# A change to a kernel

A Trainium2 kernel in raw Bass for eight cores. Each change is traced through the code before it is run; then its result is given, and at the end why.

## The inputs

From the reference program:

~~~python
kernel_name = 'mk_seq_postln_d1_jaxref_1024_683f3a'
def setup_inputs(seed: int = 0):
    np.random.seed(seed)
    _w = jnp.asarray
    def _L0_attn_setup():
        import jax, jax.numpy as jnp
        import numpy as np
        DIM = 1024
        NUM_HEADS = 16
        NUM_KV_HEADS = 2
        HEAD_DIM = DIM // NUM_HEADS
        REPEATS = NUM_HEADS // NUM_KV_HEADS
        WINDOW = 256
        HALF = WINDOW // 2
        BATCH, SEQ = (2, 2048)
        key = jax.random.key(seed)
        ks = jax.random.split(key, 9)
        sc = 1.0 / np.sqrt(DIM)
        return {'x': jax.random.normal(ks[0], (BATCH, SEQ, DIM), jnp.float32), 'Wq': jax.random.normal(ks[1], (DIM, NUM_HEADS * HEAD_DIM), jnp.float32) * sc, 'bq': jax.random.normal(ks[2], (NUM_HEADS * HEAD_DIM,), jnp.float32) * 0.01, 'Wk': jax.random.normal(ks[3], (DIM, NUM_KV_HEADS * HEAD_DIM), jnp.float32) * sc, 'bk': jax.random.normal(ks[4], (NUM_KV_HEADS * HEAD_DIM,), jnp.float32) * 0.01, 'Wv': jax.random.normal(ks[5], (DIM, NUM_KV_HEADS * HEAD_DIM), jnp.float32) * sc, 'bv': jax.random.normal(ks[6], (NUM_KV_HEADS * HEAD_DIM,), jnp.float32) * 0.01, 'Wo': jax.random.normal(ks[7], (DIM, DIM), jnp.float32) * sc, 'bo': jax.random.normal(ks[8], (DIM,), jnp.float32) * 0.01}
    _L0_attn_in = _L0_attn_setup()
    def _L0_ffn_setup():
        import jax, jax.numpy as jnp
        import numpy as np
        DIM = 1024
        def _reference_tuple_inner(x, W_r, W_k, W_v, mu_r, mu_k):
            B, T, C = x.shape
            x_prev = jnp.concatenate([jnp.zeros((B, 1, C), x.dtype), x[:, :-1, :]], axis=1)
            xr = mu_r * x + (1.0 - mu_r) * x_prev
            xk = mu_k * x + (1.0 - mu_k) * x_prev
            r = jax.nn.sigmoid(jnp.einsum('btc,dc->btd', xr, W_r))
            k = jnp.einsum('btc,dc->btd', xk, W_k)
            k_act = jnp.square(jax.nn.relu(k))
            out = r * jnp.einsum('btc,dc->btd', k_act, W_v)
            new_state = x[:, -1, :]
            return (out, new_state)
        key = jax.random.key(seed)
        ks = jax.random.split(key, 6)
        B, T, C = (8, 2048, DIM)
        x = jax.random.normal(ks[0], (B, T, C), dtype=jnp.float32)
        s = 1.0 / np.sqrt(C)
        W_r = jax.random.uniform(ks[1], (C, C), jnp.float32, -s, s)
        W_k = jax.random.uniform(ks[2], (C, C), jnp.float32, -s, s)
        W_v = jax.random.uniform(ks[3], (C, C), jnp.float32, -s, s)
        mu_r = jax.random.uniform(ks[4], (C,), jnp.float32)
        mu_k = jax.random.uniform(ks[5], (C,), jnp.float32)
        return {'x': x, 'W_r': W_r, 'W_k': W_k, 'W_v': W_v, 'mu_r': mu_r, 'mu_k': mu_k}
    _L0_ffn_in = _L0_ffn_setup()
    _d = {
        "L0_attn_x": _L0_attn_in["x"],
        "L0_attn_Wq": _L0_attn_in["Wq"],
        "L0_attn_bq": _L0_attn_in["bq"],
        "L0_attn_Wk": _L0_attn_in["Wk"],
        "L0_attn_bk": _L0_attn_in["bk"],
        "L0_attn_Wv": _L0_attn_in["Wv"],
        "L0_attn_bv": _L0_attn_in["bv"],
        "L0_attn_Wo": _L0_attn_in["Wo"],
        "L0_attn_bo": _L0_attn_in["bo"],
        "L0_ffn_W_r": _L0_ffn_in["W_r"],
        "L0_ffn_W_k": _L0_ffn_in["W_k"],
        "L0_ffn_W_v": _L0_ffn_in["W_v"],
        "L0_ffn_mu_r": _L0_ffn_in["mu_r"],
        "L0_ffn_mu_k": _L0_ffn_in["mu_k"],
    }
    _x0 = _d["L0_attn_x"]
    _d["L0_attn_x"] = jax.random.normal(jax.random.fold_in(jax.random.key(seed), 1), (4, 4096, 1024), dtype=_x0.dtype)
    del _x0
    return _d
~~~

## The kernel

This version passes the check below. Parts that the changes do not touch are left out, as marked.

~~~python
import numpy as np
import concourse.bass as bass
import concourse.mybir as mybir
from concourse.bass_utils import run_bass_kernel_spmd
from contextlib import ExitStack
F32 = mybir.dt.float32
BF16 = mybir.dt.bfloat16
AF = mybir.ActivationFunctionType
ALU = mybir.AluOpType
D = 1024
KC = 8
B_ = 4
S = 4096
T = 2048
NT = 16
NR = NT + 1
# ... lines 17 to 22 stand in the diff
HSTEP = 16
NSTEP = 8 * NT + 1
HROW = 2
NH = 4
F0 = 58
BIG = 1.0e30
def pos(t, i):
    n = 8 * t + i
    return n + (n >= HSTEP)
def step(n):
    if n == HSTEP:
        return None
    return divmod(n - (n > HSTEP), 8)
def row_tile(a):
    return a if a < HROW else a - 1
def q_group(t):
    return 0 if t < 2 else 1 + (t - 2) // 4
def key_group(t):
# ... lines 41 to 50 stand in the diff
AV_AT = {}
for _n, _t, _h in AV:
    AV_AT.setdefault(_n, []).append((_t, _h))
def row_last_av(a):
    return AV_INDEX[(None, 0)] if a == HROW else AV_INDEX[(row_tile(a), 1)]
def row_first_av(a):
    return AV_INDEX[(None, 0)] if a == HROW else AV_INDEX[(row_tile(a), 0)]
def plan_units():
    units, slots = [], {}
    def put(n, u):
        slots.setdefault(n, []).append(len(units))
        units.append(u)
    fixed = {}
    for a in range(NR):
        for b in range(2):
            fixed[o_slot(a) + b] = ("o", a, b)
    early = [("q", 0, dc) for dc in range(2, 8)] + [("K", 1, 0), ("V", 0, 0), ("V", 1, 0)]
    early += [("q", 1, dc) for dc in range(8)]
    for g in range(2, 5):
        early += [("K", g, 0), ("V", g, 0)] + [("q", g, dc) for dc in range(8)]
# ... lines 71 to 75 left out
    put(-1, ("K", 0, 0))
# ... lines 77 to 79 left out
    while early or ffn:
        if n in fixed:
            put(n, fixed[n])
        elif n < F0:
# ... lines 84 to 89 left out
            put(n, ffn.pop(0))
        n += 1
    assert not early
    return units, slots, n
UNITS, SLOT, NUNIT = plan_units()
# ... lines 95 to 101 stand in the diff
    DVE_COUNT.append((DVE_COUNT[-1] if DVE_COUNT else 0) + (_u[0] not in BY_ACT))
def slot_of(u):
    return UNIT_SLOT[INDEX[u]]
def mix_slot(h):
    return (52, 83, 115, 143)[h]
def mix_plan():
    at = {}
    for h in range(NH):
        ops = [("d", h, 0), ("d", h, 1)] + [("xk", h, c) for c in range(8)] + [("xr", h, c) for c in range(8)]
        rate = 2
        for k, op in enumerate(ops):
            at.setdefault(mix_slot(h) + k // rate, []).append(op)
        at.setdefault(mix_slot(h) + 18 // rate, []).append(("prev", h, 0))
    return at
MIX = mix_plan()
def y_slot(a):
    n = o_slot(a) + 5
    t = row_tile(a)
    if a > HROW and t % 4 == 0 and t:
        n = max(n, mix_slot(t // 4 - 1) + 10)
    if a > HROW and t % 4 == 1 and t > 4:
        n = max(n, mix_slot(t // 4 - 1) + 11)
    return n
def build_nc():
    nc = bass.Bass("TRN2", target_bir_lowering=False)
    st = ExitStack()
    def dram(name, shape, kind="ExternalInput"):
        return nc.dram_tensor(name, shape, F32, kind=kind)
    def sb(name, shape, dt=BF16):
        return st.enter_context(nc.sbuf_tensor(name, shape, dt))
    def sem(name):
        return st.enter_context(nc.semaphore(name))
    xt_in = [dram("xt%d" % g, [4, 128, 2 * XW[g]]) for g in range(5)]
    xres = dram("xres", [NR * 128, D])
    wq_in = dram("wq", [8, 128, D])
    wk_in = dram("wk", [128, D])
    wv_in = dram("wv", [128, D])
    wo_in = dram("wo", [KC, 128, D])
    wr_in = dram("wr", [KC, 128, D])
    wkf_in = dram("wkf", [KC, 128, D])
# ... lines 142 to 149 stand in the diff
    early = sb("early", [128, 4104])
    w16o = sb("w16o", [128, KC, D])
    w16r = sb("w16r", [128, KC, D])
    w16kf = sb("w16kf", [128, KC, D])
# ... lines 154 to 160 stand in the diff
    qh = sb("qh", [128, 64])
    ph = sb("ph", [128, 384])
    pth = sb("pth", [128, 3, 128])
    ao = sb("ao", [128, 2, 8, 128])
    zx = sb("zx", [128, 2, D], F32)
    yT = sb("yT", [128, KC, 528])
    krelu = sb("krelu", [128, 2, 512])
    zb = sb("zb", [128, 2, D], F32)
# ... lines 169 to 177 stand in the diff
    shal = sb("shal", [128, 2], F32)
    st1 = sb("st1", [128, 2, 12], F32)
# ... lines 180 to 186 stand in the diff
    w16k = early[:, 0:1024].rearrange("p (a b) -> p a b", b=128)
    w16v = early[:, 1024:2048].rearrange("p (a b) -> p a b", b=128)
    q0 = early[:, 2048:2048 + 8 * 257].rearrange("p (a b) -> p a b", b=257)
    dif = early[:, 0:4096].rearrange("p (a b) -> p a b", b=512)
    xk = bufx[:, 1, :].rearrange("p (a b) -> p a b", b=512)
# ... lines 192 to 198 stand in the diff
    d_wk, d_wv, d_wo = sem("d_wk"), sem("d_wv"), sem("d_wo")
    d_wr, d_wkf, d_wvf = sem("d_wr"), sem("d_wkf"), sem("d_wvf")
    d_wq = [sem("d_wq%d" % j) for j in range(8)]
    d_x0 = [sem("d_x0%d" % j) for j in range(4)]
    d_xt = [None] + [sem("d_xt%d" % g) for g in range(1, 5)]
# ... lines 204 to 224 stand in the diff
                e.wait_ge(s_ex, n - 1)
            if n == HSTEP:
                e.wait_ge(s_qh, 1)
                for g in range(2):
                    mm = e.matmul(psc[64 * g:64 * g + 64, 2 * (n % 2), 0:KB], qh[64 * g:64 * g + 64, :],
                                  k16[64 * g:64 * g + 64, 0:KB], start=True, stop=False,
                                  tile_position=(64 * g, 64 * g), skip_group_check=True)
                for g in range(2):
                    mm = masked(n, 0, g, g, 1)
                mm.then_inc(s_qk, 1)
                return
            t, i = step(n)
            if i == 0:
                e.wait_ge(s_ea, ACT_COUNT[INDEX[("K", key_group(t), 0)]])
            if t in (0, 2, 6, 10, 14):
                e.wait_ge(s_ea, ACT_COUNT[INDEX[("q", q_group(t), i)]])
            for x in range(2):
                for g in range(2):
                    s = g ^ x
                    lo = 128 * t + 64 * x
                    if t < 2:
                        q = q0[64 * g:64 * g + 64, i, 1 + lo:65 + lo]
                    else:
                        q = qy[64 * g:64 * g + 64, t, i, 64 * x:64 * x + 64]
                    mm = e.matmul(psc[64 * s:64 * s + 64, 2 * (n % 2) + x, 0:KB], q,
                                  k16[64 * g:64 * g + 64, 64 + lo:64 + lo + KB],
                                  start=True, stop=False, tile_position=(64 * g, 64 * s),
                                  skip_group_check=True)
            for x in range(2):
                for g in range(2):
                    mm = masked(n, x, g, g ^ x, 0)
            mm.then_inc(s_qk, 1)
        def unit(u):
            kind, a, b = UNITS[u]
            bank = u % 2
            if u >= 2:
                if UNITS[u - 2][0] in BY_ACT:
# ... lines 262 to 278 stand in the diff
                for kc in range(KC):
                    mm = e.matmul(pm[:, bank, 0:QHI[a] - QLO[a]],
                                  bufq[:, b, 128 * kc:128 * kc + 128],
                                  xt(a, kc, QLO[a], QHI[a]),
                                  start=(kc == 0), stop=(kc == KC - 1))
            elif kind == "o":
# ... lines 285 to 288 left out
                for kc in range(KC):
                    mm = e.matmul(pm[:, bank, :], ao[:, a % 2, kc, :], w16o[:, kc, 512 * b:512 * b + 512],
                                  start=(kc == 0), stop=(kc == KC - 1))
            elif kind == "k":
                if a == 0 and b == 0:
                    e.wait_ge(d_wkf, 128)
                for kc in range(KC):
                    if b == 0:
                        e.wait_ge(s_mix, 16 * a + kc + 1)
                    mm = e.matmul(pm[:, bank, :], w16kf[:, kc, 128 * b:128 * b + 128], xk[:, kc, :],
                                  start=(kc == 0), stop=(kc == KC - 1))
            elif kind == "r":
# ... lines 301 to 305 left out
                for kc in range(KC):
                    mm = e.matmul(pm[:, bank, :], xr[:, kc, 128 * t:128 * t + 128],
                                  w16r[:, kc, 512 * b:512 * b + 512],
                                  start=(kc == 0), stop=(kc == KC - 1))
            else:
                h, t = divmod(a, 4)
                if t == 0 and b == 0:
                    e.wait_ge(s_ka, 8 * h + 8)
                if a == 0 and b == 0:
                    e.wait_ge(d_wvf, 128)
                for kc in range(KC):
                    mm = e.matmul(pm[:, bank, :], kact[:, kc, 128 * t:128 * t + 128],
# ... lines 318 to 344 stand in the diff
                                  tile_position=(64 * x, 64 * g), skip_group_check=True)
# ... lines 346 to 352 stand in the diff
                             pth[:, 1 + k, 64 * g:64 * g + 64:8],
                             start=(k == 0), stop=False,
                             tile_position=(0, 64 * g), skip_group_check=True)
            for g in range(2):
                mm = e.matmul(po[64 * g:64 * g + 64, 0, 0:8], v16[64:128, 0, 64 * g:64 * g + 64],
                              pth[64:128, 0, 64 * g:64 * g + 64:8],
                              start=False, stop=True,
                              tile_position=(64, 64 * g), skip_group_check=True)
            mm.then_inc(s_av, 1)
        for u in SLOT[-1]:
            unit(u)
        e.wait_ge(d_mask, 16)
        e.wait_ge(d_ident, 16)
        scores(0)
        for n in range(NSLOT):
            if n + 1 < NSTEP:
# ... lines 369 to 374 stand in the diff
                else:
                    values(t, half)
    def scalar(e):
        e.add_instruction(mybir.InstLoadActFuncSet(
            name=nc.get_next_instruction_name(), act_func_set_id=0, ins=[], outs=[]))
        def exps(n):
            if n == HSTEP:
                e.wait_ge(s_mx, n + 1)
                e.activation(ph[:, 64:384], psc[:, 2 * (n % 2), 0:KB], AF.Exp,
                             bias=nmax[:, n % 4, 0:1],
# ... lines 385 to 392 stand in the diff
                                 bias=nmax[:, n % 4, x:x + 1],
                                 accum_out=sall[:, t % 2, 2 * i + x:2 * i + x + 1])
            a.then_inc(s_ex, 1)
        def evac(u):
            kind, a, b = UNITS[u]
            if kind not in BY_ACT:
# ... lines 399 to 422 stand in the diff
                        e.wait_ge(d_cols, 16)
                    e.activation(q0[:, b, :], src[:, 0:257], AF.Identity,
                                 bias=bq_s[:, b:b + 1]).then_inc(s_ea, 1)
                else:
                    w = QHI[a]
                    t0 = 2 + 4 * (a - 1)
                    e.activation(qy[:, t0:t0 + w // 128, b, :],
                                 src[:, 0:w].rearrange("p (t c) -> p t c", c=128),
                                 AF.Identity, bias=bq_s[:, b:b + 1]).then_inc(s_ea, 1)
            elif kind == "k":
                e.activation(krelu[:, b % 2, :], src, AF.Relu).then_inc(s_ea, 1)
            else:
                if a == 0 and b == 0:
                    e.wait_ge(s_mm, INDEX[("q", 4, 7)] + 1)
                if a >= 2 and b == 0:
                    e.wait_ge(s_ed, DVE_COUNT[INDEX[("v", a - 2, 1)]])
                e.activation(th[a % 2][:, 512 * b:512 * b + 512], src, AF.Tanh,
                             scale=0.5).then_inc(s_ea, 1)
        def square(h, dc):
            e.wait_ge(s_ea, ACT_COUNT[INDEX[("k", h, dc)]])
            if h >= 1 and dc == 0:
                e.wait_ge(s_mm, INDEX[("v", 4 * h - 1, 1)] + 1)
            if h == 0 and dc == 0:
                e.wait_ge(s_mm, INDEX[("q", 4, 7)] + 1)
            e.activation(kact[:, dc, :], krelu[:, dc % 2, :], AF.Square).then_inc(s_ka, 1)
        def ao_out(t, half):
            k = AV_INDEX[(t, half)]
            e.wait_ge(s_av, k + 1)
# ... lines 451 to 469 stand in the diff
            for t, half in AV_AT.get(n - 1, ()):
                ao_out(t, half)
            if n < NSTEP:
                exps(n)
            for u in SLOT.get(n - 1, ()):
                if UNITS[u][0] == "k":
                    square(UNITS[u][1], UNITS[u][2])
            for a in range(NR):
                if n == o_slot(a) + 2:
                    e.wait_ge(s_ed, DVE_COUNT[INDEX[("o", a, 1)]])
                    e.activation(y_place(a), zx[:, a % 2, :], AF.Square,
                                 accum_out=st1[:, a % 2, 2:3]).then_inc(s_sq1, 1)
                if n == o_slot(a) + 4:
                    e.wait_ge(s_ln1, a + 1)
                    e.activation(y_place(a), zx[:, a % 2, :], AF.Identity, scale=st1[:, a % 2, 8:9],
                                 bias=st1[:, a % 2, 9:10]).then_inc(s_y, 1)
            for r in range(NT):
                if n == slot_of(("v", r, 1)) + 1:
                    e.wait_ge(s_z2, r + 1)
                    e.activation(junk[:, :], zb[:, r % 2, :], AF.Square,
                                 accum_out=st2[:, r % 2, 2:3]).then_inc(s_sq2, 1)
                if n == slot_of(("v", r, 1)) + 3:
                    e.wait_ge(s_ln2, r + 1)
                    e.activation(zb[:, r % 2, :], zb[:, r % 2, :], AF.Identity,
                                 scale=st2[:, r % 2, 8:9],
                                 bias=st2[:, r % 2, 9:10]).then_inc(s_o, 1)
            for u in SLOT.get(n, ()):
# ... lines 497 to 509 stand in the diff
            e.tensor_reduce(nmax[:, n % 4, 0:b], psc[:, 2 * (n % 2):2 * (n % 2) + b, 0:KB],
                            mybir.AxisListType.X, ALU.max, negate=True).then_inc(s_mx, 1)
        def recip(t, j):
            e.wait_ge(s_ex, pos(t, 2 * j + 1) + 1)
            e.reciprocal(rall[:, t % 2, 4 * j:4 * j + 4], sall[:, t % 2, 4 * j:4 * j + 4]).then_inc(s_rc, 1)
        def norm(t, j, i):
            if i % 2 == 0:
                e.wait_ge(s_rc, 4 * t + j + 1)
            for x in range(2):
                p = p16[:, i, KB * x:KB * x + KB]
                op = e.tensor_scalar(p, p, rall[:, t % 2, 2 * i + x:2 * i + x + 1], None, ALU.mult)
            if i % 2 == 1:
                op.then_inc(s_nm, 1)
        def norm_halo():
            e.wait_ge(s_ex, HSTEP + 1)
            e.reciprocal(shal[:, 1:2], shal[:, 0:1]).then_inc(s_rch, 1)
            e.wait_ge(s_rch, 1)
            e.tensor_scalar(ph[:, 64:384], ph[:, 64:384], shal[:, 1:2], None, ALU.mult).then_inc(s_nmh, 1)
        def evac(u):
            kind, a, b = UNITS[u]
            if kind in BY_ACT:
# ... lines 531 to 540 stand in the diff
                e.wait_ge(s_ea, ACT_COUNT[INDEX[("r", a, b)]])
                if a >= 2 and b == 0:
                    e.wait_ge(d_out[a % 2], 16 * (a // 2))
                e.scalar_tensor_tensor(zb[:, a % 2, 512 * b:512 * b + 512],
                                       th[a % 2][:, 512 * b:512 * b + 512], 1.0, src,
                                       ALU.add, ALU.mult).then_inc(s_ed, 1)
                if b == 1:
                    e.wait_ge(s_ed, DVE_COUNT[u])
                    e.scalar_tensor_tensor(zb[:, a % 2, :], zb[:, a % 2, :], 0.5,
                                           qy[:, a, :, :].rearrange("p a b -> p (a b)"),
                                           ALU.mult, ALU.add,
                                           accum_out=st2[:, a % 2, 0:1]).then_inc(s_z2, 1)
        def mix(op, h, c):
            if op == "d":
                if c == 0:
                    for t in range(4):
                        e.wait_ge(d_yT[t], 16 * (h + 1))
                    if h == 0:
                        e.wait_ge(d_yh, 16)
                        e.wait_ge(s_mm, INDEX[("V", 4, 0)] + 1)
                        e.wait_ge(s_qk, pos(2, 0))
                e.tensor_tensor(dif[:, 4 * c:4 * c + 4, :], yT[:, 4 * c:4 * c + 4, 16:528],
                                yT[:, 4 * c:4 * c + 4, 15:527], ALU.subtract).then_inc(s_d, 1)
            elif op == "prev":
                e.wait_ge(s_mix, 16 * h + 16)
                e.tensor_copy(yT[:, :, 15:16], yT[:, :, 527:528]).then_inc(s_pc, 1)
            else:
                if op == "xk" and c in (0, 4):
                    e.wait_ge(s_d, 2 * h + 1 + c // 4)
                if c == 0:
                    last = [("q", 3, 7), ("k", h - 1, 7)] if op == "xk" else [("q", 4, 7), ("r", 4 * h - 1, 1)]
                    e.wait_ge(s_mm, INDEX[last[h >= 1]] + 1)
# ... lines 573 to 582 stand in the diff
                        recip(t, j)
                        norm(t, j, 2 * j)
                    if n == pos(t, 2 * j + 1) + 2:
                        norm(t, j, 2 * j + 1)
            if n == HSTEP - 4:
                e.wait_ge(s_ea, ACT_COUNT[INDEX[("q", 0, 7)]])
                e.tensor_copy(qh[:, :].rearrange("p (i r) -> p i r", r=8),
                              q0[:, :, 0:1].broadcast_to([128, 8, 8])).then_inc(s_qh, 1)
            if n == HSTEP + 1:
                norm_halo()
            for op in MIX.get(n, ()):
                mix(*op)
            for u in SLOT.get(n, ()):
                evac(u)
    def gpsimd(e):
        def x_piece(g, j):
            w = 2 * XW[g]
            e.dma_start(bufx[:, g % 2, w * j:w * j + w], xt_in[g].ap()[j]) \
                .then_inc(d_x0[j] if g == 0 else d_xt[g], 16)
        def wq_piece(j):
            e.dma_start(bufq[:, j, :], wq_in.ap()[j]).then_inc(d_wq[j], 16)
        e.dma_start(early[:, 0:1024], wk_in.ap()).then_inc(d_wk, 16)
# ... lines 605 to 607 left out
        e.dma_start(mask[:, :, :, :], mask_in.ap()).then_inc(d_mask, 16)
        e.dma_start(ident[:, :], ident_in.ap()).then_inc(d_ident, 16)
        for j in range(1, 4):
            wq_piece(j)
        e.dma_start(early[:, 1024:2048], wv_in.ap()).then_inc(d_wv, 16)
# ... lines 613 to 616 left out
        e.dma_start(bo_s[:, :], bo_in.ap()).then_inc(d_bo, 16)
        n_p = 0
        def small(ins):
            nonlocal n_p
            n_p += 1
            ins.then_inc(s_p, 1)
            e.wait_ge(s_p, n_p)
        def mean(stat, two):
            total = stat[:, 0:1]
            if two:
                small(e.tensor_tensor(stat[:, 3:4], stat[:, 0:1], stat[:, 1:2], ALU.add))
                total = stat[:, 3:4]
            small(e.tensor_scalar(stat[:, 4:5], total, -1.0 / D, 0.0, ALU.mult, ALU.add))
            small(e.tensor_tensor(stat[:, 5:6], stat[:, 4:5], stat[:, 4:5], ALU.mult))
        def rstd(stat, masked, done):
            small(e.tensor_scalar(stat[:, 6:7], stat[:, 2:3], 1.0 / D, 1e-5, ALU.mult, ALU.add))
            small(e.tensor_tensor(stat[:, 7:8], stat[:, 6:7], stat[:, 5:6], ALU.subtract))
            if masked:
                small(e.tensor_tensor(stat[:, 10:11], stat[:, 7:8], mhalf[:, :], ALU.pow))
                small(e.tensor_tensor(stat[:, 8:9], stat[:, 10:11], m_lo, ALU.mult))
# ... lines 637 to 652 stand in the diff
                if n == 8:
                    e.wait_ge(s_mm, INDEX[("V", 0, 0)] + 1)
# ... lines 655 to 662 stand in the diff
                x_piece(3, n - 19)
            if 23 <= n < 31:
                e.dma_start(w16kf[:, n - 23, :], wkf_in.ap()[n - 23]).then_inc(d_wkf, 16)
            if 34 <= n < 38:
                if n == 34:
                    e.wait_ge(s_mm, INDEX[("q", 2, 7)] + 1)
# ... lines 669 to 671 left out
            if 47 <= n < 55:
                e.dma_start(w16vf[:, n - 47, :], wvf_in.ap()[n - 47]).then_inc(d_wvf, 16)
            for a in range(NR):
                if n == o_slot(a) + 2:
                    e.wait_ge(s_ed, DVE_COUNT[INDEX[("o", a, 1)]])
# ... lines 677 to 684 stand in the diff
                    mean(st2[:, r % 2, :], False)
                    e.wait_ge(s_sq2, r + 1)
# ... lines 687 to 698 stand in the diff
                e.wait_ge(s_av, AV_INDEX[(t - 1, j // 2)] + 1)
            e.dma_start(pt[:, 2 * j:2 * j + 2, :, :].rearrange("p a c q -> p (a c) q"),
                        p16[:, 2 * j:2 * j + 2, :].rearrange("p a b -> p (a b)"),
                        transpose=True).then_inc(d_pt[j], 16)
# ... lines 703 to 710 stand in the diff
                e.wait_ge(s_pc, h)
# ... lines 712 to 728 stand in the diff
            for r in range(NT):
                if n == slot_of(("v", r, 1)) + 4:
                    e.wait_ge(s_o, r + 1)
                    e.dma_start(out.ap()[128 * r:128 * r + 128, :], zb[:, r % 2, :]) \
                        .then_inc(d_out[r % 2], 16)
        e.wait_ge(d_out[0], 16 * NT // 2)
        e.wait_ge(d_out[1], 16 * NT // 2)
    with nc.Block() as block:
        @block.sync
        def _(e):
            sync(e)
        @block.gpsimd
        def _(e):
            gpsimd(e)
        @block.tensor
        def _(e):
            tensor(e)
        @block.scalar
        def _(e):
            scalar(e)
        @block.vector
        def _(e):
            vector(e)
    st.close()
# ... lines 753 to 755 left out
def _get_nc():
    global _NC_CACHE
    if _NC_CACHE is None:
        _NC_CACHE = build_nc()
    return _NC_CACHE
def _by_chunks(w):
    return np.ascontiguousarray(w.reshape(KC, 128, w.shape[1]))
def _rows_first(w):
    n = w.shape[1]
    return np.ascontiguousarray(w.reshape(KC, 128, n).transpose(1, 0, 2))
def _host_inputs(L0_attn_x, L0_attn_Wq, L0_attn_bq, L0_attn_Wk, L0_attn_bk,
                 L0_attn_Wv, L0_attn_bv, L0_attn_Wo, L0_attn_bo,
                 L0_ffn_W_r, L0_ffn_W_k, L0_ffn_W_v, L0_ffn_mu_r, L0_ffn_mu_k):
    x = np.ascontiguousarray(np.asarray(L0_attn_x, dtype=np.float32))
    heads = np.array([h for i in range(8) for h in (i, 8 + i)])
    order = (heads[:, None] * 64 + np.arange(64)[None, :]).reshape(-1)
    wq = _rows_first(np.asarray(L0_attn_Wq, np.float32)[:, order])
    w = np.arange(KB)[None, :]
    masks = []
    for r in (np.arange(128)[:, None] % 64, np.full((128, 1), 63)):
        m = np.where((w >= r) & (w <= r + 255), 0.0, -BIG).reshape(128, 5, 64)
        masks.append(m[:, 0:5:4, :])
    shared = dict(
        wq=np.ascontiguousarray(wq.reshape(128, KC, 8, 128).transpose(2, 0, 1, 3)).reshape(8, 128, D),
        wk=_rows_first(np.asarray(L0_attn_Wk, np.float32)).reshape(128, D),
        wv=_rows_first(np.asarray(L0_attn_Wv, np.float32)).reshape(128, D),
        wo=_by_chunks(np.asarray(L0_attn_Wo, np.float32)[order, :]),
        wr=_by_chunks(np.asarray(L0_ffn_W_r, np.float32).T),
# ... lines 784 to 791 stand in the diff
    for core in range(8):
        b, h = divmod(core, 2)
        t0 = h * T
        lo = t0 - 192
        xp = np.zeros((XC, D), dtype=np.float32)
        s_lo, s_hi = max(lo, 0), min(lo + XC, S)
        xp[s_lo - lo:s_hi - lo, :] = x[b, s_lo:s_hi, :]
        xT = np.ascontiguousarray(xp.T).reshape(KC, 128, XC).transpose(1, 0, 2)
# ... lines 800 to 806 stand in the diff
        cols[:, 20:28] = np.asarray(L0_ffn_mu_k, np.float32).reshape(8, 128).T
        m = dict(shared)
        for g in range(5):
            xg = xT[:, :, XO[g]:XO[g] + XW[g]].reshape(128, 4, 2 * XW[g])
            m["xt%d" % g] = np.ascontiguousarray(xg.transpose(1, 0, 2))
        rows = [xp[192 + 128 * t:320 + 128 * t, :] for t in range(NT)]
        rows.insert(HROW, np.broadcast_to(xp[191:192, :], (128, D)))
        m["xres"] = np.ascontiguousarray(np.concatenate(rows, 0))
        m["cols"] = cols
        in_maps.append(m)
    return in_maps
def kernel(**inputs):
# ... lines 819 to 821 left out
    full = np.empty((B_, S, D), dtype=np.float32)
    for core in range(8):
        b, h = divmod(core, 2)
        full[b, h * T:(h + 1) * T, :] = np.asarray(res.results[core]["out"])
    return full
~~~

## The check

Each version is built for the chip and then run in the instruction-level simulator with its race detector on. The run must end, and the outputs must be finite and agree with the reference within bounds. A version can fail by a data race, a semaphore race, a deadlock, NaN or inf, wrong values, a read of memory that it has not written, or a refusal by the build. The simulator fills memory that was never written with NaN and refuses most reads of bytes that still belong to an earlier tile.

## Change 1, to the kernel above

~~~diff
--- before.py
+++ after.py
@@ -17,6 +17,8 @@
 XC = 2368
 XO = (0, 448, 960, 1472, 1984)
 XW = (448, 512, 512, 512, 384)
+VT = (4, 4, 4, 4, 3)
+TP = 6
 QLO = (191, 0, 0, 0, 0)
 QHI = (448, 512, 512, 512, 256)
 KB = 320
@@ -41,10 +43,18 @@
     return (t + 3) // 4
 def o_slot(a):
     if a <= HROW:
-        return (20, 23, 27)[a]
+        return (20, 23, 28)[a]
     return pos(row_tile(a), 7) + 8
+def zx_slot(a):
+    return 13 + 2 * a if a < 2 else o_slot(a - 2) + 5
 def av_slot(t, half):
     return pos(t, 4 * half + 3) + 5
+TPS = sorted([(pos(t, i) + 2 + (i % 2 == 0), t, i) for t in range(TP) for i in range(8)]
+             + [(HSTEP + 3, None, 0)], key=lambda x: x[0])
+TP_INDEX = {(t, i): k for k, (_, t, i) in enumerate(TPS)}
+TP_AT = {}
+for _n, _t, _i in TPS:
+    TP_AT.setdefault(_n, []).append((_t, _i))
 AV = sorted([(av_slot(t, h), t, h) for t in range(NT) for h in range(2)] + [(HSTEP + 6, None, 0)],
             key=lambda x: x[0])
 AV_INDEX = {(t, h): k for k, (_, t, h) in enumerate(AV)}
@@ -95,7 +105,7 @@
 INDEX = {u: k for k, u in enumerate(UNITS)}
 UNIT_SLOT = {k: n for n, us in SLOT.items() for k in us}
 NSLOT = NUNIT + 8
-BY_ACT = "KVqkr"
+BY_ACT = "Kqkr"
 ACT_COUNT, DVE_COUNT = [], []
 for _u in UNITS:
     ACT_COUNT.append((ACT_COUNT[-1] if ACT_COUNT else 0) + (_u[0] in BY_ACT))
@@ -142,8 +152,9 @@
     wvf_in = dram("wvf", [KC, 128, D])
     cols_in = dram("cols", [128, 32])
     bo_in = dram("bo", [128, D])
+    bv_in = dram("bv", [128, 128])
     mask_in = dram("mask", [128, 2, 2, 64])
-    ident_in = dram("ident", [128, 64])
+    ident_in = dram("ident", [128, 128])
     out = dram("out", [T, D], "ExternalOutput")
     bufx = sb("bufx", [128, 2, 4096])
     bufq = sb("bufq", [128, 8, D])
@@ -154,7 +165,6 @@
     w16vf = sb("w16vf", [128, KC, D])
     qy = sb("qy", [128, NT, 8, 128])
     k16 = sb("k16", [128, XC])
-    vt = sb("vt", [128, 512])
     v16 = sb("v16", [128, 19, 128])
     p16 = sb("p16", [128, 8, 2 * KB])
     pt = sb("pt", [128, 8, 5, 128])
@@ -169,9 +179,10 @@
     junk = sb("junk", [128, D])
     bo_s = sb("bo_s", [128, D], F32)
     mask = sb("mask_s", [128, 2, 2, 64])
-    ident = sb("ident_s", [128, 64])
+    ident = sb("ident_s", [128, 128])
     cols = sb("cols_s", [128, 32], F32)
-    bkm = sb("bkm", [128, 4], F32)
+    bv_b = sb("bv_b", [128, 128], F32)
+    bkm = sb("bkm", [128, 2], F32)
     nmax = sb("nmax", [128, 4, 2], F32)
     sall = sb("sall", [128, 2, 16], F32)
     rall = sb("rall", [128, 2, 16], F32)
@@ -180,7 +191,8 @@
     st2 = sb("st2", [128, 2, 12], F32)
     mhalf = sb("mhalf", [128, 1], F32)
     psc = st.enter_context(nc.psum_tensor("psc", [128, 4, 512], F32))
-    po = st.enter_context(nc.psum_tensor("po", [128, 2, 512], F32))
+    po = st.enter_context(nc.psum_tensor("po", [128, 2, 256], F32))
+    ptp = st.enter_context(nc.psum_tensor("ptp", [128, 1024], BF16))
     pm = st.enter_context(nc.psum_tensor("pm", [128, 2, 512], F32))
     def xt(g, kc, lo, hi):
         return bufx[:, g % 2, kc * XW[g] + lo:kc * XW[g] + hi]
@@ -192,7 +204,7 @@
     xr = bufx[:, 0, :].rearrange("p (a b) -> p a b", b=512)
     kact = bufq[:, 0:4, :].rearrange("p a (b c) -> p (a b) c", c=512)
     th = [bufq[:, 4 + 2 * h:6 + 2 * h, :].bitcast(F32).rearrange("p a b -> p (a b)") for h in range(2)]
-    bq_s, bk_s, bv_s = cols[:, 0:8], cols[:, 8:9], cols[:, 9:10]
+    bq_s, bk_s = cols[:, 0:8], cols[:, 8:9]
     m_lo, m_hi = cols[:, 10:11], cols[:, 11:12]
     mur_s, muk_s = cols[:, 12:20], cols[:, 20:28]
     d_cols, d_mask, d_ident, d_bo = sem("d_cols"), sem("d_mask"), sem("d_ident"), sem("d_bo")
@@ -204,21 +216,22 @@
     d_xres = [sem("d_xres%d" % j) for j in range(2)]
     d_out = [sem("d_out%d" % j) for j in range(2)]
     d_pt = [sem("d_pt%d" % j) for j in range(4)]
-    d_pth, d_vt = sem("d_pth"), sem("d_vt")
+    d_bv = sem("d_bv")
     d_yT = [sem("d_yT%d" % j) for j in range(4)]
     d_yh = sem("d_yh")
-    s_qk, s_mm, s_av = sem("s_qk"), sem("s_mm"), sem("s_av")
+    s_qk, s_mm, s_av, s_tp = sem("s_qk"), sem("s_mm"), sem("s_av"), sem("s_tp")
     s_cst, s_mx, s_rc, s_nm = sem("s_cst"), sem("s_mx"), sem("s_rc"), sem("s_nm")
     s_rch, s_nmh, s_qh = sem("s_rch"), sem("s_nmh"), sem("s_qh")
+    s_te = sem("s_te")
     s_ed, s_z2, s_pc, s_d, s_mix = sem("s_ed"), sem("s_z2"), sem("s_pc"), sem("s_d"), sem("s_mix")
     s_ex, s_ea, s_ao, s_sq1 = sem("s_ex"), sem("s_ea"), sem("s_ao"), sem("s_sq1")
     s_y, s_ka, s_sq2, s_o = sem("s_y"), sem("s_ka"), sem("s_sq2"), sem("s_o")
-    s_p, s_ln1, s_ln2 = sem("s_p"), sem("s_ln1"), sem("s_ln2")
+    s_p, s_ln1, s_ln2, s_zx = sem("s_p"), sem("s_ln1"), sem("s_ln2"), sem("s_zx")
     def tensor(e):
         def masked(n, x, g, s, kind):
             edges = psc[64 * s:64 * s + 64, 2 * (n % 2) + x, 0:KB] \
                 .rearrange("p (c w) -> p c w", w=64)[:, 0:5:4, :]
-            return e.matmul(edges, ident[64 * g:64 * g + 64, :], mask[64 * g:64 * g + 64, kind, :, :],
+            return e.matmul(edges, ident[64 * g:64 * g + 64, 64 * g:64 * g + 64], mask[64 * g:64 * g + 64, kind, :, :],
                             start=False, stop=True, tile_position=(64 * g, 64 * s), skip_group_check=True)
         def scores(n):
             if n >= 2:
@@ -262,17 +275,27 @@
                     e.wait_ge(s_ea, ACT_COUNT[u - 2])
                 else:
                     e.wait_ge(s_ed, DVE_COUNT[u - 2])
-            if kind in "KV":
-                w, w_sem = (w16k, d_wk) if kind == "K" else (w16v, d_wv)
-                if kind == "K" and a >= 1:
+            if kind == "K":
+                if a >= 1:
                     e.wait_ge(d_xt[a], 64)
+                else:
+                    e.wait_ge(d_wk, 16)
+                for kc in range(KC):
+                    if a == 0 and kc % 2 == 0:
+                        e.wait_ge(d_x0[kc // 2], 16)
+                    mm = e.matmul(pm[:, bank, 0:XW[a]], w16k[:, kc, :], xt(a, kc, 0, XW[a]),
+                                  start=(kc == 0), stop=(kc == KC - 1))
+            elif kind == "V":
                 if a == 0:
-                    e.wait_ge(w_sem, 16)
-                for kc in range(KC):
-                    if a == 0 and kind == "K" and kc % 2 == 0:
-                        e.wait_ge(d_x0[kc // 2], 16)
-                    mm = e.matmul(pm[:, bank, 0:XW[a]], w[:, kc, :], xt(a, kc, 0, XW[a]),
-                                  start=(kc == 0), stop=(kc == KC - 1))
+                    e.wait_ge(d_wv, 16)
+                    for kc in range(KC):
+                        e.matmul(pm[64:128, bank, 0:128], xt(0, kc, 0, 64), w16v[:, kc, :],
+                                 start=(kc == 0), stop=(kc == KC - 1), tile_position=(0, 64))
+                for j in range(a == 0, VT[a]):
+                    lo = 128 * j - 64 * (a == 0)
+                    for kc in range(KC):
+                        mm = e.matmul(pm[:, bank, 128 * j:128 * j + 128], xt(a, kc, lo, lo + 128),
+                                      w16v[:, kc, :], start=(kc == 0), stop=(kc == KC - 1))
             elif kind == "q":
                 if a == 0:
                     e.wait_ge(d_wq[b], 16)
@@ -318,27 +341,41 @@
                                   w16vf[:, kc, 512 * b:512 * b + 512],
                                   start=(kc == 0), stop=(kc == KC - 1))
             mm.then_inc(s_mm, 1)
+        def p_chunks(t, i):
+            k = TP_INDEX[(t, i)]
+            if k >= 1:
+                e.wait_ge(s_te, k)
+            if t is None:
+                e.wait_ge(s_nmh, 1)
+            else:
+                e.wait_ge(s_nm, 4 * t + i // 2 + 1)
+            p = ph if t is None else p16[:, i, :]
+            for c in range(3 if t is None else 5):
+                mm = e.transpose(ptp[:, 128 * c:128 * c + 128], p[:, 128 * c:128 * c + 128], ident[:, :])
+            mm.then_inc(s_tp, 1)
         def values(t, half):
             if AV_INDEX[(t, half)] >= 1:
                 e.wait_ge(s_ao, AV_INDEX[(t, half)])
-            e.wait_ge(d_pt[2 * half], 16 * (t + 1))
-            e.wait_ge(d_pt[2 * half + 1], 16 * (t + 1))
+            if t < TP:
+                e.wait_ge(s_te, TP_INDEX[(t, 4 * half + 3)] + 1)
+            else:
+                e.wait_ge(d_pt[2 * half], 16 * (t - TP + 1))
+                e.wait_ge(d_pt[2 * half + 1], 16 * (t - TP + 1))
             if half == 0:
-                e.wait_ge(d_vt, 16 * (min((t + 3) // 4, 4) + 1))
+                e.wait_ge(s_ed, DVE_COUNT[INDEX[("V", min((t + 3) // 4, 4), 0)]])
             pairs = slice(4 * half, 4 * half + 4)
             for x in range(2):
                 for k in range(2):
                     for g in range(2):
                         s = g ^ x
-                        e.matmul(po[64 * g:64 * g + 64, x, 0:256],
+                        e.matmul(po[64 * g:64 * g + 64, x, :],
                                  v16[:, t + 1 + x + k, 64 * g:64 * g + 64],
                                  pt[:, pairs, 3 * x + k, 64 * s:64 * s + 64],
                                  start=(k == 0), stop=False,
                                  tile_position=(0, 64 * g), skip_group_check=True)
-            for x in range(2):
                 for g in range(2):
                     s = g ^ x
-                    mm = e.matmul(po[64 * g:64 * g + 64, x, 0:256],
+                    mm = e.matmul(po[64 * g:64 * g + 64, x, :],
                                   v16[64 * x:64 * x + 64, t + 3 - 2 * x, 64 * g:64 * g + 64],
                                   pt[64 * x:64 * x + 64, pairs, 2, 64 * s:64 * s + 64],
                                   start=False, stop=True,
@@ -346,7 +383,7 @@
             mm.then_inc(s_av, 1)
         def values_halo():
             e.wait_ge(s_ao, AV_INDEX[(None, 0)])
-            e.wait_ge(d_pth, 16)
+            e.wait_ge(s_te, TP_INDEX[(None, 0)] + 1)
             for k in range(2):
                 for g in range(2):
                     e.matmul(po[64 * g:64 * g + 64, 0, 0:8], v16[:, 1 + k, 64 * g:64 * g + 64],
@@ -369,6 +406,8 @@
                 scores(n + 1)
             for u in SLOT.get(n, ()):
                 unit(u)
+            for t, i in TP_AT.get(n, ()):
+                p_chunks(t, i)
             for t, half in AV_AT.get(n, ()):
                 if t is None:
                     values_halo()
@@ -385,8 +424,10 @@
                              accum_out=shal[:, 0:1]).then_inc(s_ex, 1)
                 return
             t, i = step(n)
-            if t >= 1 and i % 2 == 0:
-                e.wait_ge(d_pt[i // 2], 16 * t)
+            if 1 <= t <= TP and i % 2 == 0:
+                e.wait_ge(s_tp, TP_INDEX[(t - 1, i + 1)] + 1)
+            elif t > TP and i % 2 == 0:
+                e.wait_ge(d_pt[i // 2], 16 * (t - TP))
             e.wait_ge(s_mx, n + 1)
             for x in range(2):
                 a = e.activation(p16[:, i, KB * x:KB * x + KB], psc[:, 2 * (n % 2) + x, 0:KB], AF.Exp,
@@ -399,24 +440,20 @@
                 return
             src = pm[:, u % 2, :]
             e.wait_ge(s_mm, u + 1)
-            if kind in "KV":
-                if a == 0 and kind == "K":
+            if kind == "K":
+                if a == 0:
                     e.wait_ge(s_cst, 1)
-                if a >= 1 and kind == "V":
-                    e.wait_ge(d_vt, 16 * a)
-                dst = k16[:, XO[a]:XO[a] + XW[a]] if kind == "K" else vt[:, 64 * (a == 0):64 * (a == 0) + XW[a]]
-                bias = bk_s if kind == "K" else bv_s
-                edge = bkm[:, 0:2] if kind == "K" else bkm[:, 2:4]
+                dst = k16[:, XO[a]:XO[a] + XW[a]]
                 if a == 0:
-                    e.activation(dst[:, 0:192], src[:, 0:192], AF.Identity, bias=edge[:, 0:1])
+                    e.activation(dst[:, 0:192], src[:, 0:192], AF.Identity, bias=bkm[:, 0:1])
                     e.activation(dst[:, 192:448], src[:, 192:448], AF.Identity,
-                                 bias=bias).then_inc(s_ea, 1)
+                                 bias=bk_s).then_inc(s_ea, 1)
                 elif a == 4:
-                    e.activation(dst[:, 0:256], src[:, 0:256], AF.Identity, bias=bias)
+                    e.activation(dst[:, 0:256], src[:, 0:256], AF.Identity, bias=bk_s)
                     e.activation(dst[:, 256:384], src[:, 256:384], AF.Identity,
-                                 bias=edge[:, 1:2]).then_inc(s_ea, 1)
+                                 bias=bkm[:, 1:2]).then_inc(s_ea, 1)
                 else:
-                    e.activation(dst, src, AF.Identity, bias=bias).then_inc(s_ea, 1)
+                    e.activation(dst, src, AF.Identity, bias=bk_s).then_inc(s_ea, 1)
             elif kind == "q":
                 if a == 0:
                     if b == 0:
@@ -451,19 +488,16 @@
             a = HROW if t is None else t + (t >= HROW)
             if a >= 2 and half == 0:
                 e.wait_ge(s_mm, INDEX[("o", a - 2, 1)] + 1)
-            if a == HROW + 2 and half == 0:
-                e.wait_ge(d_yh, 16)
             if t is None:
                 e.activation(ao[:, a % 2, :, :],
                              po[:, 0, 0:8].unsqueeze(2).broadcast_to([128, 8, 128]),
                              AF.Copy).then_inc(s_ao, 1)
                 return
             e.activation(ao[:, a % 2, 4 * half:4 * half + 4, :].rearrange("p i (x q) -> p x i q", q=64),
-                         po[:, :, 0:256].rearrange("p x (i q) -> p x i q", q=64),
+                         po[:, :, :].rearrange("p x (i q) -> p x i q", q=64),
                          AF.Copy).then_inc(s_ao, 1)
         def y_place(a):
-            where = ao[:, a % 2, :, :] if a == HROW else qy[:, row_tile(a), :, :]
-            return where.rearrange("p a b -> p (a b)")
+            return junk[:, :] if a == HROW else qy[:, row_tile(a), :, :].rearrange("p a b -> p (a b)")
         for u in SLOT[-1]:
             evac(u)
         for n in range(NSLOT):
@@ -497,13 +531,10 @@
                 evac(u)
     def vector(e):
         e.memset(mhalf[:, :], -0.5)
-        e.memset(vt[:, 0:64], 0.0)
         e.memset(ph[:, 0:64], 0.0)
         e.wait_ge(d_cols, 16)
         e.tensor_tensor(bkm[:, 0:1], bk_s, m_lo, ALU.mult)
-        e.tensor_tensor(bkm[:, 1:2], bk_s, m_hi, ALU.mult)
-        e.tensor_tensor(bkm[:, 2:3], bv_s, m_lo, ALU.mult)
-        e.tensor_tensor(bkm[:, 3:4], bv_s, m_hi, ALU.mult).then_inc(s_cst, 1)
+        e.tensor_tensor(bkm[:, 1:2], bk_s, m_hi, ALU.mult).then_inc(s_cst, 1)
         def maxima(n):
             e.wait_ge(s_qk, n + 1)
             b = 1 if n == HSTEP else 2
@@ -531,10 +562,28 @@
                 return
             src = pm[:, u % 2, :]
             e.wait_ge(s_mm, u + 1)
-            if kind == "o":
+            if kind == "V":
+                def rows(p0, j0, j1, m):
+                    w = 128 * (j1 - j0)
+                    return e.scalar_tensor_tensor(
+                        v16[p0:128, 4 * a + j0:4 * a + j1, :],
+                        bv_b[p0:128, :].unsqueeze(1).broadcast_to([128 - p0, j1 - j0, 128]), m,
+                        src[p0:128, 128 * j0:128 * j0 + w].rearrange("p (j d) -> p j d", d=128),
+                        ALU.mult, ALU.add)
+                if a == 0:
+                    e.wait_ge(d_bv, 16)
+                    rows(64, 0, 1, m_lo[64:128, :])
+                    rows(0, 1, 2, m_lo)
+                    rows(0, 2, 4, 1.0).then_inc(s_ed, 1)
+                elif a == 4:
+                    rows(0, 0, 2, 1.0)
+                    rows(0, 2, 3, m_hi).then_inc(s_ed, 1)
+                else:
+                    rows(0, 0, 4, 1.0).then_inc(s_ed, 1)
+            elif kind == "o":
                 z = zx[:, a % 2, 512 * b:512 * b + 512]
                 if b == 0:
-                    e.wait_ge(d_xres[a % 2], 16 * (a // 2 + 1))
+                    e.wait_ge(s_zx, a + 1)
                 e.scalar_tensor_tensor(z, src, 1.0, z, ALU.mult, ALU.add,
                                        accum_out=st1[:, a % 2, b:b + 1]).then_inc(s_ed, 1)
             else:
@@ -573,10 +622,20 @@
                 dst, mu = (xk, muk_s) if op == "xk" else (xr, mur_s)
                 e.scalar_tensor_tensor(dst[:, c, :], dif[:, c, :], mu[:, c:c + 1],
                                        yT[:, c, 15:527], ALU.mult, ALU.add).then_inc(s_mix, 1)
+        def p_out(t, i):
+            k = TP_INDEX[(t, i)]
+            e.wait_ge(s_tp, k + 1)
+            if t is not None and t >= 1:
+                e.wait_ge(s_av, AV_INDEX[(t - 1, i // 4)] + 1)
+            dst = pth if t is None else pt[:, i, :, :]
+            last = 3 if t is None else 5
+            e.tensor_copy(dst[:, :, :], ptp[:, 0:128 * last].rearrange("p (c q) -> p c q", q=128)).then_inc(s_te, 1)
         maxima(0)
         for n in range(NSLOT):
             if n + 1 < NSTEP:
                 maxima(n + 1)
+            for t, i in TP_AT.get(n - 1, ()):
+                p_out(t, i)
             for t in range(NT):
                 for j in range(4):
                     if n == pos(t, 2 * j + 1) + 1:
@@ -637,16 +696,11 @@
             else:
                 small(e.tensor_tensor(stat[:, 8:9], stat[:, 7:8], mhalf[:, :], ALU.pow))
             e.tensor_tensor(stat[:, 9:10], stat[:, 4:5], stat[:, 8:9], ALU.mult).then_inc(done, 1)
-        n_b = 0
-        def residual(a):
-            nonlocal n_b
-            if a >= 2:
-                e.wait_ge(s_y, a - 1)
+        def add_bias(a):
             if a == 0:
                 e.wait_ge(d_bo, 16)
-            small(e.tensor_copy(zx[:, a % 2, :], bo_s[:, :]))
-            e.dma_start(zx[:, a % 2, :], xres.ap()[128 * a:128 * a + 128, :],
-                        accum_op=ALU.add).then_inc(d_xres[a % 2], 16)
+            e.wait_ge(d_xres[a % 2], 16 * (a // 2 + 1))
+            e.tensor_tensor(zx[:, a % 2, :], zx[:, a % 2, :], bo_s[:, :], ALU.add).then_inc(s_zx, 1)
         e.wait_ge(s_cst, 1)
         for n in range(NSLOT):
             if 8 <= n < 12:
@@ -655,8 +709,6 @@
                 x_piece(2, n - 8)
             if 11 <= n < 19:
                 e.dma_start(w16o[:, n - 11, :], wo_in.ap()[n - 11]).then_inc(d_wo, 16)
-            if n in (12, 14):
-                residual((n - 12) // 2)
             if 19 <= n < 23:
                 if n == 19:
                     e.wait_ge(s_mm, INDEX[("q", 1, 7)] + 1)
@@ -677,8 +729,8 @@
                     mean(st1[:, a % 2, :], True)
                     e.wait_ge(s_sq1, a + 1)
                     rstd(st1[:, a % 2, :], a == HROW, s_ln1)
-                if n == o_slot(a) + 5 and a + 2 < NR:
-                    residual(a + 2)
+                if n == zx_slot(a) + 2:
+                    add_bias(a)
             for r in range(NT):
                 if n == slot_of(("v", r, 1)) + 1:
                     e.wait_ge(s_z2, r + 1)
@@ -687,12 +739,7 @@
                     rstd(st2[:, r % 2, :], False, s_ln2)
     def sync(e):
         e.dma_start(cols[:, :], cols_in.ap()).then_inc(d_cols, 16)
-        def v_transpose(g):
-            e.wait_ge(s_ea, ACT_COUNT[INDEX[("V", g, 0)]])
-            w = 384 if g == 4 else 512
-            if g == 0:
-                e.wait_ge(s_cst, 1)
-            e.dma_start(v16[:, 4 * g:4 * g + w // 128, :], vt[:, 0:w], transpose=True).then_inc(d_vt, 16)
+        e.dma_start(bv_b[:, :], bv_in.ap()).then_inc(d_bv, 16)
         def p_transpose(t, j):
             e.wait_ge(s_nm, 4 * t + j + 1)
             if t >= 1:
@@ -703,8 +750,7 @@
         def y_transpose(a):
             e.wait_ge(s_y, a + 1)
             if a == HROW:
-                e.dma_start(yT[:, :, 0:16], ao[0:16, a % 2, :, :].rearrange("p a b -> p (a b)"),
-                            transpose=True).then_inc(d_yh, 16)
+                e.dma_start(yT[:, :, 0:16], junk[0:16, :], transpose=True).then_inc(d_yh, 16)
                 return
             h, t = divmod(row_tile(a), 4)
             if h >= 1 and t == 0:
@@ -712,17 +758,18 @@
             e.dma_start(yT[:, :, 16 + 128 * t:144 + 128 * t],
                         qy[:, row_tile(a), :, :].rearrange("p a b -> p (a b)"),
                         transpose=True).then_inc(d_yT[t], 16)
+        def residual(a):
+            if a >= 2:
+                e.wait_ge(s_y, a - 1)
+            e.dma_start(zx[:, a % 2, :], xres.ap()[128 * a:128 * a + 128, :]).then_inc(d_xres[a % 2], 16)
         for n in range(NSLOT):
-            for t in range(NT):
+            for a in range(NR):
+                if n == zx_slot(a):
+                    residual(a)
+            for t in range(TP, NT):
                 for j in range(4):
                     if n == pos(t, 2 * j + 1) + 2:
                         p_transpose(t, j)
-            if n == HSTEP + 1:
-                e.wait_ge(s_nmh, 1)
-                e.dma_start(pth[:, :, :], ph[:, :], transpose=True).then_inc(d_pth, 16)
-            for u in SLOT.get(n - 1, ()):
-                if UNITS[u][0] == "V":
-                    v_transpose(UNITS[u][1])
             for a in range(NR):
                 if n == y_slot(a):
                     y_transpose(a)
@@ -784,8 +831,9 @@
         wkf=_by_chunks(np.asarray(L0_ffn_W_k, np.float32).T),
         wvf=_by_chunks(np.asarray(L0_ffn_W_v, np.float32).T),
         bo=np.ascontiguousarray(np.broadcast_to(np.asarray(L0_attn_bo, np.float32)[None, :], (128, D))),
+        bv=np.ascontiguousarray(np.broadcast_to(np.asarray(L0_attn_bv, np.float32)[None, :], (128, 128))),
         mask=np.stack(masks, 1).astype(np.float32),
-        ident=np.tile(np.eye(64, dtype=np.float32), (2, 1)),
+        ident=np.eye(128, dtype=np.float32),
     )
     bq = np.asarray(L0_attn_bq, np.float32)[order].reshape(8, 128).T
     in_maps = []
@@ -800,7 +848,6 @@
         cols = np.zeros((128, 32), dtype=np.float32)
         cols[:, 0:8] = bq
         cols[:, 8] = np.asarray(L0_attn_bk, np.float32)
-        cols[:, 9] = np.asarray(L0_attn_bv, np.float32)
         cols[:, 10] = 0.0 if h == 0 else 1.0
         cols[:, 11] = 1.0 if h == 0 else 0.0
         cols[:, 12:20] = np.asarray(L0_ffn_mu_r, np.float32).reshape(8, 128).T
~~~

### Trace

1. Hunks in order.
- Constants: `VT`, `TP = 6`. `o_slot(2)` goes 27 to 28; `zx_slot`, `TPS`, `TP_INDEX` and `TP_AT` are new.
- `BY_ACT` loses V, so V evacuation moves to DVE and counts in `s_ed`.
- Memory: `bv_b` added, `ident` 128 wide, `vt` removed, `bkm` narrowed. PSUM: `po` shrinks to `[128,2,256]` F32 and `ptp` `[128,1024]` BF16 is new.
- Semaphores: `d_bv`, `s_tp`, `s_te`, `s_zx` added; `d_pth`, `d_vt` removed.
- PE: `masked` slices `ident`; the V unit puts x in the stationary place; `p_chunks` is new; `values` and `values_halo` change waits; the loop calls `p_chunks`.
- ACT: `exps` waits on `s_tp` for `1 <= t <= TP`; V evacuation leaves; `y_place(HROW)` becomes `junk`.
- DVE: V evacuation, wait on `s_zx`, `p_out`, and a call to it in the loop.
- GpSimd: `residual` becomes `add_bias`. Sync: loads `bv`, does the plain residual load, drops the V and halo transposes, and keeps P transposes for t >= 6.
- Host: `bv`, a 128 identity, column 9 dropped.

2. PSUM space. `psc` takes 4 banks, `po` 2*256*4 = 2048 bytes = 1 bank, `ptp` 1024*2 = 2048 bytes = 1 bank, `pm` 2. The sum is 8, which fits exactly. SBUF: minus 1024 for `vt`, plus 512 for `bv_b`, plus 128 for `ident`; it shrinks.

3. `po` in one bank. Could the `start` of x=1 destroy x=0? The Trainium skill's PSUM page says a `first_mm` clears bits, not data, over the bank and the quadrants written. The new loop finishes the `stop=True` matmuls of x=0 before `start=(k == 0)` of x=1. For each g the quadrants are disjoint. The x=0 sums are complete and stay.

4. V layout. For a=0, `range(a == 0, VT[a])` is 1, 2, 3, with `lo` = 64, 192, 320, ending at 448 = `XW[0]`. j=0 writes partitions 64 to 127 from columns 0 to 63. So `v16[p, j]` holds column 128j-64+p; group 1 begins at j=4, column 448 = `XO[1]`; group 4 has 3 blocks = 384. Each group in the bank stops before the next starts.
Evacuation masks: `rows(64,0,1,m_lo)` and `rows(0,1,2,m_lo)` cover columns 0 to 191, matching the K edge. `rows(0,2,3,m_hi)` in group 4 covers 256 to 383. Is the unwritten `v16[0:64, 0]` read? `values` uses indices from t+1, and the halo reads `v16[64:128, 0]`. It is not read.

5. V readiness. `values(t, 0)` waits for group min((t+3)//4, 4): t=0 reads up to index 3 (group 0), t=4 up to 7 (group 1), t=15 up to 18 (group 4). All are covered.

6. `TPS` by hand. The slot is `pos(t, i) + 2 + (i % 2 == 0)`. (0,0): 0+2+1 = 3. (0,1): 1+2+0 = 3. (0,2) and (0,3): 5. (1,6): 14+3 = 17; (1,7): 15+2 = 17. The halo: 19. (2,0): 17+3 = 20; (2,1): 18+2 = 20. So both members of each pair share one slot. Indices: (0,0) is 0, (0,1) is 1.

7. PE, slot 3. Before the loop `scores(0)` runs, and loop n runs `scores(n + 1)`; each call ends in `mm.then_inc(s_qk, 1)`. After `scores(4)` in loop 3, `s_qk` can reach 5. Then come the slot's units and `p_chunks(0, 0)`: k = 0, no `s_te` wait, `s_nm` >= 1. DVE gives `s_nm` 1 in its loop 3 with `norm(0, 0, 1)`, since pos(0,1)+2 = 3; before it stands `maxima(4)`, needing `s_qk` >= 5, which `scores(4)` supplies. So the first five transposes go, and `s_tp` becomes 1.
Next in the same slot is `p_chunks(0, 1)`: k = 1, so `e.wait_ge(s_te, k)` asks for `s_te` >= 1.

8. Who supplies `s_te` 1? Only `p_out`, through `tensor_copy(...).then_inc(s_te, 1)`. The DVE loop calls it as `for t, i in TP_AT.get(n - 1, ())`, so slot 3's entries are handled in DVE loop 4. That call stands after `if n + 1 < NSTEP: maxima(n + 1)`, which in loop 4 is `maxima(5)`: `e.wait_ge(s_qk, n + 1)` with n = 5, so `s_qk` >= 6.
The sixth increment comes from `scores(5)`, issued by PE in loop 4. PE is in loop 3, behind its wait on `s_te`.

9. Does something else break the ring? Could PE pass `scores(5)` ahead of the wait? The skill's TensorE page allows only LDWEIGHTS to be pulled ahead; matmuls stay in program order, and the wait stands in PE's instruction stream. Could DVE take `p_out` before `maxima(5)`? DVE is strict FIFO and the wait precedes it. Another increment of `s_te`? `s_te` appears only in `p_chunks`, `values`, `values_halo` and `p_out`; the first three wait. Another of `s_qk`? `scores` alone, in both its branches. The left-out lines between `maxima` and `p_out` do not exist: that hunk prints the loop head contiguously.
The ring is PE on `s_te` -> DVE on `s_qk` -> PE. It depends on no timing.

10. Can something fail before slot 3? V units are not in the first entries of `early`, and `junk`, the residual loads (slot 13) and `add_bias` come later. The bias move waits `d_bo` and `d_xres` and increments `s_zx`, matched by `e.wait_ge(s_zx, a + 1)`. The transpose output is BF16 from BF16, legal as the skill says transposes write the input dtype; 5*128 = 640 matches `2 * KB`; `ident` is waited on with `d_ident`. `tensor_copy` from PSUM to SBUF on DVE is legal.

11. Weighing. The bank packing, V layout and masks close. The pairing of two chunks in one slot over a single `ptp` buffer, with the copy one DVE slot later and behind `maxima(n + 1)`, makes a circular wait at slot 3 on every schedule. The forecast is a deadlock, met first at `p_chunks(0, 1)`, ahead of any possible later race.

Verdict before the run: it deadlocks (chance of passing: 3 in 100).

### Result

The version deadlocked.

~~~text
DeadlockException: Deadlock detected!
simulate(): machine quiescent with 5 timeline(s) still parked — deadlock:
  Core 0: PE waits for DVE, DVE waits for PE.
  Core 0: PE is stuck at I-973 (EventSemaphore, just before kernel.py:354): s_te (Sem151) is 0 and must be >= 1. DVE I-5692 (TensorCopy, kernel.py:632) would add 1, but comes 3 instructions after I-5689, where DVE is stuck; 48 more instructions would add to it.
  Core 0: DVE is stuck at I-5689 (EventSemaphore, just before kernel.py:541): s_qk (Sem140) is 5 and must be >= 6. PE I-989 (Matmult, kernel.py:234) would add 1, but comes 16 instructions after I-973, where PE is stuck; 123 more instructions would add to it.
  Core 0: ACT is stuck at I-4733 (EventSemaphore, just before kernel.py:461): s_mm (Sem141) is 7 and must be >= 8. PE I-999 (Matmult, kernel.py:303) would add 1, but comes 26 instructions after I-973, where PE is stuck; 172 more instructions would add to it.
  Core 0: SP is stuck at I-50 (EventSemaphore, just before kernel.py:764): s_y (Sem161) is 0 and must be >= 1. ACT I-4842 (Activation, kernel.py:518) would add 1, but comes 109 instructions after I-4733, where ACT is stuck; 16 more instructions would add to it.
  Core 0: PL is stuck at I-295 (EventSemaphore, just before kernel.py:659): s_mm (Sem141) is 7 and must be >= 11. PE I-999 (Matmult, kernel.py:303) would add 1, but comes 26 instructions after I-973, where PE is stuck; 172 more instructions would add to it.
~~~

## Trying a fix

Steps 6 to 9 already found it: PE at I-973 wants `s_te` >= 1, while DVE at I-5689 wants `s_qk` >= 6. The `TPS` key pairs chunks. A repair must put each chunk one slot after its predecessor; `pos(t, i) + 3` does so for every pair.

~~~diff
--- before.py
+++ after.py
@@ -50,5 +50,5 @@
 def av_slot(t, half):
     return pos(t, 4 * half + 3) + 5
-TPS = sorted([(pos(t, i) + 2 + (i % 2 == 0), t, i) for t in range(TP) for i in range(8)]
+TPS = sorted([(pos(t, i) + 3, t, i) for t in range(TP) for i in range(8)]
              + [(HSTEP + 3, None, 0)], key=lambda x: x[0])
 TP_INDEX = {(t, i): k for k, (_, t, i) in enumerate(TPS)}
~~~

Slots become distinct; the halo keeps 19 because `pos` skips 16. For its `s_te` wait, PE slot n needs only the copy in DVE loop n, behind `scores(n + 1)`, already issued. Values at pos+5 follow the last copy at pos+4, and `exps` still trails its transposes by several slots. Space and counts stay. The risk is a race or bad value in the new V, `junk` or `po` paths, hidden so far; each traces clean. Chance of passing: 83 in 100.

The patched version failed with a data race.

~~~text
PsumBankConflict: PSUM bank conflict (core 0): PE WRITE(po) and the earlier PE WRITE(po) both use PSUM bank 4, partitions 0-31, and nothing orders them: the earlier instruction is PE instruction #259 and engine PE is only synchronized with PE instructions through #217. PSUM collision: two Tensor Engine matmuls from different row tiles (stationary operands at SBUF partitions 0 and 64, tiling mode 64x64) write the same PSUM bank quadrant (partitions 0-63 and 0-63) without ordering. The PE array runs different row tiles of one tiling mode concurrently; on trn2 this is NRT error 1004 (PSUM_COLLISION) at 4 or more fp32 columns per matmul and silently wrong sums at 1-2 columns. Order the two with a semaphore wait, or put them on different banks. (neuron-cc's scheduler fences such pairs, in a pass concourse does not run; Tile serializes the accesses to each PSUM bank.)
[cut]
~~~

### A second try, on top of the first

The first fault is gone; a second, hidden by it and wrongly cleared in trace step 3, shows (message cut). `po` `[128, 2, 256]` puts x = 0 and x = 1 in bank 4. In `values`, the closing matmuls have K = 64 and `tile_position=(64 * x, 64 * g)`: row tile 0 for x = 0, row tile 64 for x = 1, both on quadrants 64g to 64g+63. PE #259 is an unsynchronized earlier write, since PE is synchronized only through #217. Program order and disjoint columns do not separate row tiles. PSUM's 8 banks are full, so the repair supplies a completion wait: x = 0's last matmul increments a new semaphore, and x = 1 waits for `2 * t + half + 1`. The halo uses only row tile 64 at K = 64; `psc` keeps row tiles on different quadrants.

~~~diff
--- before.py
+++ after.py
@@ -223,5 +223,5 @@
     s_cst, s_mx, s_rc, s_nm = sem("s_cst"), sem("s_mx"), sem("s_rc"), sem("s_nm")
     s_rch, s_nmh, s_qh = sem("s_rch"), sem("s_nmh"), sem("s_qh")
-    s_te = sem("s_te")
+    s_te, s_po = sem("s_te"), sem("s_po")
     s_ed, s_z2, s_pc, s_d, s_mix = sem("s_ed"), sem("s_z2"), sem("s_pc"), sem("s_d"), sem("s_mix")
     s_ex, s_ea, s_ao, s_sq1 = sem("s_ex"), sem("s_ea"), sem("s_ao"), sem("s_sq1")
@@ -366,4 +366,6 @@
             pairs = slice(4 * half, 4 * half + 4)
             for x in range(2):
+                if x == 1:
+                    e.wait_ge(s_po, 2 * t + half + 1)
                 for k in range(2):
                     for g in range(2):
@@ -381,4 +383,6 @@
                                   start=False, stop=True,
                                   tile_position=(64 * x, 64 * g), skip_group_check=True)
+                if x == 0:
+                    mm.then_inc(s_po, 1)
             mm.then_inc(s_av, 1)
         def values_halo():
~~~

Each `values` call adds one before it waits, and calls run in the order (t, 0), (t, 1), so the count is exact; the halo adds none. The wait is on matmuls already issued by PE, so no ring forms. Matmuls complete in order, so the g = 1 increment covers g = 0. The next call still waits on `s_ao`. One semaphore more is the only resource. Later V, `junk` or residual paths remain unrun, which holds the chance down. Chance of passing: 82 in 100.

The patched version passed the check.

The deadlock stays gone, and the `po` conflict with it: all slots ran and the values agreed (the patched version was not run on a chip). The patch cures both faults but orders more than the message asked, since x = 1's K = 128 matmuls wait too, where only its closing pair had to. "each traces clean" was false: `po` collided. "must put each chunk one slot after" is too strong: `p_out` could also have moved.

## Why change 1 failed

The rule for the first fault, from the code and the message: neither stream can pass its own wait to reach the increment that the other needs. Before the change no chunk passed through `ptp`: the P transposes were DMAs that waited on `s_nm`, so PE waited for no DVE copy of a chunk.

The rule for the second, from the second message: row tiles of one tiling mode run concurrently, so two of them may write one bank and quadrant only with a completion wait or an explicit drain between. Before the change `po` gave each x its own bank, and in `values` each x has one row tile at K = 64.

A chip would hang on the first fault too (not run): the Trainium skill's hang page lists unsatisfiable semaphore waits as a cause, and DVE is strict FIFO.

The trace in hindsight. Steps 7 and 8 decided the first run, and their counts held. Step 10 is false where it says "the residual loads (slot 13) and `add_bias` come later": SP is not held to PE's slots. It was parked at `s_y` >= 1, which `residual(2)` asks at slot 25 (likely the wait named), so `residual(0)` and `residual(1)` had been issued. The `add_bias` half agrees with Pool parked at `s_mm` >= 11, likely its slot 8 wait. Step 3 examined only the `start` bits of the shared `po` bank, not its two row tiles, so "The bank packing, V layout and masks close" in step 11 was false for the bank. The V layout and masks, which the first run did not test in full, held when the patched version passed.

To carry over. When two producer steps that share one buffer are scheduled in the same slot, check that the consumer's release of the first does not stand behind a wait which the producer satisfies only after its own wait for that release. When outputs are packed into one PSUM bank, check the row tiles of their matmuls as well as the accumulation bits.
